# A change to a kernel

A Trainium2 kernel in raw Bass. Each change is traced through the code before it is run; then its result is given, and at the end why.

## The inputs

The reference program's inputs, by name, type and shape:

~~~text
L0_attn_hidden_states: float32 [1, 1024, 512]
L0_attn_Wq_a: float32 [512, 192]
L0_attn_q_a_ln_w: float32 [192]
L0_attn_Wq_b: float32 [192, 6144]
L0_attn_Wkv_a: float32 [512, 128]
L0_attn_kv_a_ln_w: float32 [64]
L0_attn_Wkv_b: float32 [64, 8192]
L0_attn_Wo: float32 [4096, 512]
L0_ffn_gate_w: float32 [1792, 512]
L0_ffn_gate_su: float32 [1792, 4]
L0_ffn_gate_sv: float32 [4, 512]
L0_ffn_up_w: float32 [1792, 512]
L0_ffn_up_su: float32 [1792, 4]
L0_ffn_up_sv: float32 [4, 512]
L0_ffn_down_w: float32 [512, 1792]
L0_ffn_down_su: float32 [512, 4]
L0_ffn_down_sv: float32 [4, 1792]
L1_attn_attn_qkvw: float32 [512, 1536]
L1_attn_attn_qkvb: float32 [1536]
L1_attn_attn_ow: float32 [512, 512]
L1_attn_attn_ob: float32 [512]
L1_ffn_qweight: int32 [512, 512]
L1_ffn_scales: float32 [8192, 1]
L1_ffn_zeros: float32 [8192, 1]
L1_ffn_bias: float32 [512]
~~~

## The kernel

This version passes the check below. Parts that the changes do not touch are left out, as marked.

~~~python
import concourse.bass as bass
from concourse import mybir
from contextlib import ExitStack
F32 = mybir.dt.float32
F32R = mybir.dt.float32r
BF16 = mybir.dt.bfloat16
I32 = mybir.dt.int32
ALU = mybir.AluOpType
ACT = mybir.ActivationFunctionType
AX = mybir.AxisListType
P = 128
S = 1024
D = 512
NT = S // P
ND = D // P
BANK = 512
NHALF = S // BANK
LN_EPS = 1e-5
H = 32
QR, CR = 192, 64
NOPE, ROPE, VD = 128, 64, 128
# ... lines 22 to 30 left out
HD = 16
GROUPS = H // 4
MHA_SCALE = float(HD ** -0.5)
QGROUP = 32
def wait(engine, semaphore, value):
    if isinstance(value, int) and value <= 0:
        return
    engine.wait_ge(semaphore, value)
# ... lines 39 to 47 left out
def norm_block(nc, name, x, hT, ident, project=None, out_dram=None, x_dram=None, scalar_work=None, vector_work=None,
               sync_work=None, projected=None, hT_dram=None):
    with ExitStack() as ctx:
        sem = lambda n: ctx.enter_context(nc.semaphore(f"{name}_{n}"))
        sb = lambda n, s, d=F32: ctx.enter_context(nc.sbuf_tensor(f"{name}_{n}", s, d))
# ... lines 53 to 55 left out
        if hT is not None:
            h_ready, ht_ready, ht_used = sem("h_ready"), sem("ht_ready"), sem("ht_used")
            parts = isinstance(hT, tuple)
# ... lines 59 to 64 left out
        py = [ctx.enter_context(nc.psum_tensor(f"{name}_py{i}", [P, D], F32)) for i in range(2)]
# ... lines 66 to 72 left out
        ahead = int(hT is not None and scalar_work is None)
# ... lines 74 to 96 left out
        def _(act):
# ... lines 98 to 101 left out
            for t in range(NT):
# ... lines 103 to 109 left out
                if hT is not None:
                    act.wait_ge(ht_ready, t + 1)
                    nc.scalar.copy((hT[0] if parts else hT)[:, :, t * P:(t + 1) * P], pt[t % 2][:]
                                   ).then_inc(hT_hi_ready if parts else ht_used, 1)
        @block.vector
        def _(dve):
            done = [0]
            def then(instruction):
                done[0] += 1
                instruction.then_inc(dve_done, 1)
                dve.wait_ge(dve_done, done[0])
# ... lines 121 to 130 left out
            def take_x(t):
                if x_dram is not None:
                    dve.wait_ge(x_in[sum(t >= end for _, end in x_tiles)], 16)
                if project is not None:
                    n = norms * t
                    reciprocal(n)
                    nc.vector.tensor_scalar(yn[:], py[t % 2][:], mv[:, n % 2, 0:1], rstd[:, n % 2:n % 2 + 1],
                                            ALU.subtract, ALU.mult).then_inc(y_used, 1)
# ... lines 139 to 147 left out
            def put_h(t):
                if hT is not None:
# ... lines 150 to 152 left out
                    nc.vector.tensor_scalar(hn[:, t % 2, :], x[:, t, :], mv[:, n % 2, 0:1], rstd[:, n % 2:n % 2 + 1],
                                            ALU.subtract, ALU.mult).then_inc(h_ready, 1)
# ... lines 155 to 201 left out
def front(nc, io, ident, m, pe_scratch, rows_scratch):
    sem = Semaphores(nc, "fr")
    with ExitStack() as ctx:
        sb = lambda n, s, d=F32: ctx.enter_context(nc.sbuf_tensor(f"fr_{n}", s, d))
# ... lines 206 to 213 left out
        raw, qn = sb("raw", [P, NT, QR + CR + ROPE]), sb("qn", [P, NT, QR])
# ... lines 215 to 229 left out
        ps = [ctx.enter_context(nc.psum_tensor(f"fr_ps{i}", [P, BANK], F32)) for i in range(8)]
        pt = [ps[i][:].rearrange("p (k n) -> p k n", k=ND) for i in range(2)]
        down, turn = ps[2:4], ps[4:6]
        pq, turned = ps[0:4], [ps[i][:].rearrange("p (k n) -> p k n", k=4) for i in range(6, 8)]
# ... lines 234 to 247 left out
        half = QR - P
        @block.sync
        def _(sp):
            rows = io["x"].rearrange("(t p) d -> p t d", p=P)
            sp.dma_start(x[:, 0:1, :], rows[:, 0:1, :]).then_inc(x_in[0], 16)
            sp.dma_start(ident[:], io["ident"]).then_inc(ident_in, 16)
            sp.dma_start(x[:, 1:2, :], rows[:, 1:2, :]).then_inc(x_in[1], 16)
            sp.dma_start(w_a[:], io["w_a"]).then_inc(w_a_in, 16)
            for t in range(2, NT, 2):
                sp.dma_start(x[:, t:t + 2, :], rows[:, t:t + 2, :]).then_inc(x_in[1 + t // 2], 16)
# ... lines 258 to 338 left out
        def _(act):
# ... lines 340 to 345 left out
            def take_down(t):
# ... lines 347 to 352 left out
                nc.scalar.copy(raw[:, t, :], down[t % 2][:, 0:QR + CR + ROPE]).then_inc(down_used, 1)
# ... lines 354 to 376 left out
            def take_pe(n):
# ... lines 378 to 381 left out
                nc.scalar.copy(pe_out[:, c % 2, :, tile_of(t)], turned[n % 2]).then_inc(pt_used, 1)
# ... lines 383 to 405 left out
        def _(dve):
            done = [0]
            def then(instruction):
                done[0] += 1
                instruction.then_inc(dve_done, 1)
                dve.wait_ge(dve_done, done[0])
# ... lines 412 to 416 left out
            def put_h(t):
# ... lines 418 to 420 left out
                nc.vector.tensor_scalar(hn[:, t % HN, :], x[:, t, :], mv[:, t, 0:1], ln_rstd[:, t:t + 1],
                                        ALU.subtract, ALU.mult).then_inc(h_ready, 1)
# ... lines 423 to 484 left out
        def _(pool):
            nc.gpsimd.memset(w_pe_lo[half:P, 1, :].bitcast(F32), 0.0).then_inc(pool_done, 1)
            pool.wait_ge(pool_done, 1)
            for n in range(WCUT):
                a, cut = n // (WCUT // 2), H * ROPE // (WCUT // 2)
                rows = slice(0, P if a == 0 else half)
                cols = slice(n % (WCUT // 2) * cut, (n % (WCUT // 2) + 1) * cut)
                pool.wait_ge(w_hi_ready, n + 1)
                nc.gpsimd.tensor_tensor(w_pe_lo[rows, a, cols], w_pe[rows, a, cols], w_pe_hi[rows, a, cols].bitcast(F32),
                                        ALU.subtract).then_inc(w_ready, 1)
# ... lines 495 to 504 left out
def mla_heads(nc, io, ident, m, pe_scratch, r_scratch, a_scratch):
    sem = Semaphores(nc, "mh")
    with ExitStack() as ctx:
        sb = lambda n, s, d=F32: ctx.enter_context(nc.sbuf_tensor(f"mh_{n}", s, d))
# ... lines 509 to 519 left out
        probs = sb("probs", [P, 2, S])
        minus_max = sb("minus_max", [P, 4])
# ... lines 522 to 526 left out
        score_ps = [ctx.enter_context(nc.psum_tensor(f"mh_score{i}", [P, S], F32)) for i in range(2)]
        turn_ps = [ctx.enter_context(nc.psum_tensor(f"mh_turn{i}", [P, 4, P], F32)) for i in range(2)]
        mix_ps = ctx.enter_context(nc.psum_tensor("mh_mix", [P, BANK], F32))
# ... lines 530 to 535 left out
        scores_ready, max_ready, probs_ready = sem("scores_ready"), sem("max_ready"), sem("probs_ready")
# ... lines 537 to 557 left out
        def _(sp):
# ... lines 559 to 565 left out
            def spread_rows(i, half):
# ... lines 567 to 571 left out
                for e in range(2):
                    row = r_scratch[i, half, 4 * e:4 * e + 4, :].rearrange("t q -> (t q)").unsqueeze(0)
                    sp.dma_start(spread[e * CR:(e + 1) * CR, :], row.to_broadcast([CR, BANK])).then_inc(spread_in, 16)
            def store(i, half):
                sp.wait_ge(mix_taken, 2 * i + half + 1)
                tiles = a_scratch[4 * half:4 * half + 4, :, i, :].rearrange("t p q -> p t q")
                sp.dma_start(tiles, mixed[:].rearrange("p (t q) -> p t q", t=4)).then_inc(mixed_out, 16)
# ... lines 579 to 599 left out
        def _(pe):
# ... lines 601 to 622 left out
            def prep_rows(i, half):
                pe.wait_ge(prep_used, row_no(i, half))
                pe.wait_ge(inverse_ready, 2 * i + half + 1)
                nc.tensor.transpose(prep_ps[0:8, 0:P], inverse[:, half, :], ident[:]).then_inc(prep_ready, 1)
            def scores(i, s):
                t, e = divmod(s, 2)
                if s == 0 or s == 8:
                    pe.wait_ge(prep_used, queries_no(i, s // 8) + 1)
                    pe.wait_ge(pe_lo_ready, 4 * i + 2 + s // 4)
                wait(pe, probs_ready, SLOTS * i + s - 1)
                q = slice(t * P, (t + 1) * P)
                for k0, k1, base in score_pieces(t):
                    out, k = score_ps[s % 2][:, base + k0:base + k1], slice(k0, k1)
                    diagonal = k1 == (t + 1) * P
                    nc.tensor.matmul(out, q_hi[:, i % 2, e, q], m["kt_hi"][e][:, k], start=True, stop=False)
                    nc.tensor.matmul(out, q_hi[:, i % 2, e, q], m["kt_lo"][e][:, k], start=False, stop=False)
                    last = nc.tensor.matmul(out, q_lo[:, i % 2, e, q], m["kt_hi"][e][:, k], start=False, stop=not diagonal)
                    if diagonal:
                        last = nc.tensor.matmul(score_ps[s % 2][:, base + k1 - P:base + k1], ident_bf[:], mask[:],
                                                start=False, stop=True)
                last.then_inc(scores_ready, 1)
            def turn(i, s):
                t, e = divmod(s, 2)
                pe.wait_ge(probs_ready, SLOTS * i + s + 1)
                if s >= 8 or e == 0:
                    wait(pe, dve_turned, dve_groups_before(i, s))
                    for j in range(min(t + 1, 4)):
                        last = nc.tensor.transpose(turn_ps[0][:, j, :], probs[:, s % 2, j * P:(j + 1) * P], ident[:])
                    last.then_inc(turns_ready, 1)
                if s >= 8 or e == 1:
                    wait(pe, act_turned, act_groups_before(i, s))
                    for j in range(4 if s >= 8 else 0, t + 1):
                        last = nc.tensor.transpose(turn_ps[1][:, j % 4, :], probs[:, s % 2, j * P:(j + 1) * P], ident[:])
                    last.then_inc(turns_ready, 1)
# ... lines 657 to 715 left out
        def _(act):
# ... lines 717 to 719 left out
            def take_output(i):
                act.wait_ge(prep_ready, output_no(i) + 1)
                nc.scalar.mul(w_hi[:, i, :], prep_ps[:], m["kw2"][:, 0:1]).then_inc(w_out_ready, 1)
            def take_queries(i, half):
                act.wait_ge(prep_ready, queries_no(i, half) + 1)
                for e in range(2):
                    rows = rows_of(e)[0]
                    last = nc.scalar.copy(q_hi[rows, i % 2, e, half_of(half)], prep_ps[rows, :])
                last.then_inc(q_hi_ready, 1)
            def take_rotary(i, e):
                act.wait_ge(pe_in, 16 * (i + 1))
                rows = rows_of(e)[1]
                nc.scalar.copy(q_hi[rows, i % 2, e, :], pe32[rows, :]).then_inc(pe_hi_ready, 1)
# ... lines 733 to 736 left out
            def exp(i, s):
                t, e = divmod(s, 2)
                n = SLOTS * i + s
                act.wait_ge(max_ready, n + 1)
                if n >= 2:
                    act.wait_ge(turns_ready, groups_before(i, s - 1) if s else groups_before(i, 0) - 2)
                base, width = score_pieces(t)[0][2], (t + 1) * P
                nc.scalar.activation(probs[:, s % 2, 0:width], score_ps[s % 2][:, base:base + width], ACT.Exp,
                                     bias=minus_max[:, s % 4:s % 4 + 1],
                                     accum_out=sums[:, i % 2, t // 4, 4 * e + t % 4:4 * e + t % 4 + 1]).then_inc(probs_ready, 1)
            def take_turned(i, s):
                t, e = divmod(s, 2)
                q = slice(t % 4 * P, (t % 4 + 1) * P)
                if s >= 8:
                    act.wait_ge(turns_ready, groups_before(i, s) + 2)
                    wait(act, mix_ready, 2 * i)
                    nc.scalar.copy(high_turned[:, 4:t + 1, e, q], turn_ps[1][:, 0:t - 3, :]).then_inc(act_turned, 1)
                elif e == 1:
                    act.wait_ge(turns_ready, groups_before(i, s) + 1)
                    wait(act, mix_ready, 2 * i - 1)
                    nc.scalar.copy(low_turned[:, 0:t + 1, e, q], turn_ps[1][:, 0:t + 1, :]).then_inc(act_turned, 1)
# ... lines 758 to 788 left out
        def _(dve):
            nc.vector.tensor_copy(mask[:], m["mask"][:]).then_inc(consts, 1)
            nc.vector.tensor_copy(ident_bf[:], ident[:]).then_inc(consts, 1)
# ... lines 792 to 797 left out
            def lower_output(i):
                dve.wait_ge(w_out_ready, i + 1)
                nc.vector.scalar_tensor_tensor(w_lo[:, i, :], prep_ps[:], m["kw2"][:, 0:1], w_hi[:, i, :].bitcast(F32),
                                               ALU.mult, ALU.subtract).then_inc(prep_used, 1)
            def lower_queries(i, half):
                dve.wait_ge(q_hi_ready, 2 * i + half + 1)
                for e in range(2):
                    rows = rows_of(e)[0]
                    place = (rows, i % 2, e, half_of(half))
                    last = nc.vector.tensor_tensor(q_lo[place], prep_ps[rows, :], q_hi[place].bitcast(F32), ALU.subtract)
                last.then_inc(prep_used, 1)
            def take_max(i, s):
                t = s // 2
                dve.wait_ge(scores_ready, SLOTS * i + s + 1)
                base, width = score_pieces(t)[0][2], (t + 1) * P
                nc.vector.reduce_max(minus_max[:, s % 4:s % 4 + 1], score_ps[s % 2][:, base:base + width], AX.X, negate=True
                                     ).then_inc(max_ready, 1)
            def take_turned(i, s):
                t, e = divmod(s, 2)
                q = slice(t % 4 * P, (t % 4 + 1) * P)
                if s >= 8:
                    dve.wait_ge(turns_ready, groups_before(i, s) + 1)
                    wait(dve, mix_ready, 2 * i)
                    nc.vector.tensor_copy(high_turned[:, 0:4, e, q], turn_ps[0][:]).then_inc(dve_turned, 1)
                elif e == 0:
                    dve.wait_ge(turns_ready, groups_before(i, s) + 1)
                    wait(dve, mix_ready, 2 * i - 1)
                    nc.vector.tensor_copy(low_turned[:, 0:t + 1, e, q], turn_ps[0][:, 0:t + 1, :]).then_inc(dve_turned, 1)
            def invert(i, half):
                dve.wait_ge(probs_ready, SLOTS * i + 8 * (half + 1))
# ... lines 828 to 830 left out
            def take_mix(i, half):
# ... lines 832 to 835 left out
                nc.vector.tensor_tensor(mixed[:], mix_ps[:], spread[:], ALU.mult).then_inc(mix_taken, 1)
# ... lines 837 to 872 left out
        def _(pool):
            nc.gpsimd.memset(absorbed_lo[QR - P:P, 1, :].bitcast(F32), 0.0).then_inc(zeroed, 1)
            for i in range(PAIRS):
                pool.wait_ge(pe_hi_ready, 2 * (i + 1))
                for half in range(2):
                    for e in range(2):
                        rows = rows_of(e)[1]
                        place = (rows, i % 2, e, half_of(half))
# ... lines 881 to 890 left out
def mla_output(nc, io, ident, m, a_scratch, x_dram_out, hT_dram, out_dram):
    with ExitStack() as ctx:
        sem = lambda n: ctx.enter_context(nc.semaphore(f"mo_{n}"))
        sb = lambda n, s, d=F32: ctx.enter_context(nc.sbuf_tensor(f"mo_{n}", s, d))
# ... lines 895 to 898 left out
        flat = lambda part, t: part[:, t % 2, :, :].rearrange("p a n -> p (a n)")
# ... lines 900 to 902 left out
        def scalar_work(act, t):
            act.wait_ge(a_loaded[t % 2], 16 * (t // 2 + 1))
            wait(act, used, t - 1)
            nc.scalar.copy(flat(a_hi, t), a_in[:, t % 2, :]).then_inc(a_hi_ready, 1)
# ... lines 907 to 922 left out
def ffn_inner(nc, io, hT_dram, x, d, down_hi, down_lo):
    with ExitStack() as ctx:
        sem = lambda s: ctx.enter_context(nc.semaphore(f"ff_{s}"))
        sb = lambda n, s, dt=F32: ctx.enter_context(nc.sbuf_tensor(f"ff_{n}", s, dt))
# ... lines 927 to 941 left out
        cleared, sides_in, hT_in = sem("cleared"), sem("sides_in"), [sem(f"hT_in{i}") for i in range(NHALF)]
# ... lines 943 to 948 left out
        last = NI // 2 - 1
# ... lines 950 to 958 left out
        def _(pool):
            nc.gpsimd.memset(sides_f[:, RIGHT:SIDES], 0.0).then_inc(cleared, 1)
# ... lines 961 to 963 left out
        def _(sp):
# ... lines 965 to 967 left out
            sp.wait_ge(cleared, 2)
# ... lines 969 to 979 left out
        def _(pe):
            def scales(it, a):
# ... lines 982 to 1002 left out
            pe.wait_ge(hT_ready, NHALF)
# ... lines 1004 to 1042 left out
        def _(dve):
            def scale(it, a):
                dve.wait_ge(w_in[a], 16 * times(it, a))
                wait(dve, scale_ready, it + 1)
                nc.vector.tensor_tensor(w[:, a, :], w[:, a, :], scale_ps[:], ALU.mult).then_inc(scaled, 1)
# ... lines 1048 to 1054 left out
            def join(it, half):
                wait(dve, gated_ready, 2 * it + half + 1)
                wait(dve, up_ready, 2 * it + half + 1)
                nc.vector.tensor_tensor(d[:, bass.ds(it, 1), half_of(half)].rearrange("p a n -> p (a n)"),
                                        gated[:, half, :], up_ps[half][:], ALU.mult).then_inc(d_ready, 1)
            nc.vector.memset(sides_f[:, 0:RIGHT], 0.0).then_inc(cleared, 1)
# ... lines 1061 to 1064 left out
            for half in range(NHALF):
                dve.wait_ge(hT_hi_ready, half + 1)
                nc.vector.tensor_tensor(hT_lo[:, :, half_of(half)], hT[:, :, half_of(half)],
                                        hT_hi[:, :, half_of(half)].bitcast(F32), ALU.subtract).then_inc(hT_ready, 1)
            scale(0, 0)
            lower(0, 0)
            def body(it, a):
                if not is_last(it):
                    scale(it + 1, 1 - a)
                join(it, 0)
                if not is_last(it):
                    lower(it + 1, 1 - a)
                join(it, 1)
            looped(dve, body)
def mha_inputs(nc, io, h, spare, w_hi, w_lo, hi, lo, scratch):
    with ExitStack() as ctx:
        sem = lambda s: ctx.enter_context(nc.semaphore(f"ai_{s}"))
        sb = lambda n, s, dt=F32: ctx.enter_context(nc.sbuf_tensor(f"ai_{n}", s, dt))
# ... lines 1083 to 1086 left out
        ps = [ctx.enter_context(nc.psum_tensor(f"ai_ps{i}", [P, BANK], F32)) for i in range(4)]
# ... lines 1088 to 1092 left out
        NQK = 2 * ND * NHALF
        of = lambda part, c: part[:, ND * c:ND * (c + 1), :]
        @block.sync
        def _(sp):
# ... lines 1097 to 1101 left out
            for n in range(NQK):
                blk, half = divmod(n, NHALF)
                for part, buf, done in ((0, hi, hi_ready), (1, lo, lo_ready)):
                    sp.wait_ge(done, n + 1)
# ... lines 1106 to 1117 left out
        def _(pe):
            for n in range(NQK + NT):
                wait(pe, full_ready, min(n - 3, NQK))
                wait(pe, v_ready, n - 3 - NQK)
                blk, half = divmod(n, NHALF)
# ... lines 1123 to 1134 left out
        def _(act):
# ... lines 1136 to 1140 left out
            for n in range(NQK):
                blk = n // NHALF
# ... lines 1143 to 1146 left out
                nc.scalar.activation(full[:, n % 3, :], ps[n % 4][:], ACT.Identity, bias=bias_qk[:, blk:blk + 1]
                                     ).then_inc(full_ready, 1)
        @block.vector
        def _(dve):
            def lower(c):
                dve.wait_ge(w_hi_ready, c + 1)
                nc.vector.tensor_tensor(of(w_lo, c), w[c], of(w_hi, c).bitcast(F32), ALU.subtract).then_inc(w_ready, 1)
            for v in values:
                nc.vector.memset(v[:, :, HD:2 * HD], 1.0)
            lower(0)
            for n in range(NQK):
                if n in (1, 3):
                    lower((n + 1) // 2)
                dve.wait_ge(full_ready, n + 1)
                if n >= 3:
                    dve.wait_ge(part_out[n % 3], 32 * (n // 3))
                nc.vector.tensor_copy(hi[:, n % 3, :], full[:, n % 3, :]).then_inc(hi_ready, 1)
                dve.wait_ge(hi_ready, n + 1)
                nc.vector.tensor_tensor(lo[:, n % 3, :], full[:, n % 3, :], hi[:, n % 3, :].bitcast(F32), ALU.subtract
                                        ).then_inc(lo_ready, 1)
            dve.wait_ge(bias_in, 32)
            for t in range(NT):
                dve.wait_ge(ready, NQK + t + 1)
                if t >= 2:
                    dve.wait_ge(v_out[t % 2], 16 * (t // 2))
                nc.vector.tensor_tensor(values[t % 2][:, :, 0:HD], ps[(NQK + t) % 4][:].rearrange("p (h r) -> p h r", h=H),
                                        bias_v[:].rearrange("p (h r) -> p h r", h=H), ALU.add).then_inc(v_ready, 1)
def mha_heads(nc, io, ident, scratch, later):
# ... lines 1175 to 1276 stand in the diff
        def _(pool):
            n = [0]
            def then(instruction):
# ... lines 1280 to 1324 stand in the diff
                half, j = divmod(u, NT)
                if u == 0:
                    wait(pe, v_in[a], 16 * (g // DEPTH + 1))
                if j == 0:
# ... lines 1329 to 1379 stand in the diff
                    exp(g, u, 1)
                    if u == 0 and g:
# ... lines 1382 to 1408 stand in the diff
        sb = lambda n, s, dt=F32: ctx.enter_context(nc.sbuf_tensor(f"ar_{n}", s, dt))
        sums, inverse = sb("sums", [H, S]), sb("inverse", [H, S])
        rows_hi, rows_lo = sb("rows_hi", [H, S], F32R), sb("rows_lo", [H, S], F32R)
        select_f, select = sb("select_f", [H, ND, P]), sb("select", [H, ND, P], F32R)
        c = sb("c", [P, ND, S])
        ps = [ctx.enter_context(nc.psum_tensor(f"ar_ps{i}", [P, BANK], F32)) for i in range(4)]
        loads, c_in = sem("loads"), sem("c_in")
        ready, spreads, c_ready, c_hi_ready = (sem(s) for s in ("ready", "spreads", "c_ready", "c_hi_ready"))
        block = ctx.enter_context(nc.Block())
        pieces = [(k, slice(half * BANK, (half + 1) * BANK)) for k in range(ND) for half in range(NHALF)]
        @block.sync
        def _(sp):
            sp.dma_start(sums[:], scratch["ctx"][:, HD, :]).then_inc(loads, 16)
            sp.dma_start(select_f[:], io["select_mha"]).then_inc(loads, 16)
            heads = P // HD
            for k in range(ND):
                for h in range(heads):
                    sp.dma_start(c[h * HD:(h + 1) * HD, k, :], scratch["ctx"][heads * k + h, 0:HD, :]).then_inc(c_in, 16)
        @block.tensor
        def _(pe):
            pe.wait_ge(ready, 4)
            for n, (k, cols) in enumerate(pieces):
                wait(pe, c_ready, n - 3)
                nc.tensor.matmul(ps[n % 4][:], select[:, k, :], rows_hi[:, cols], start=True, stop=False)
                nc.tensor.matmul(ps[n % 4][:], select[:, k, :], rows_lo[:, cols], start=False, stop=True).then_inc(spreads, 1)
        @block.scalar
        def _(act):
# ... lines 1436 to 1443 left out
        def _(dve):
# ... lines 1445 to 1447 left out
            nc.vector.tensor_tensor(rows_lo[:], inverse[:], rows_hi[:].bitcast(F32), ALU.subtract).then_inc(ready, 1)
            dve.wait_ge(c_in, 16 * H)
            def lower(n):
                k, cols = pieces[n]
                dve.wait_ge(c_hi_ready, n + 1)
                nc.vector.tensor_tensor(c_lo[:, k, cols], c[:, k, cols], c_hi[:, k, cols].bitcast(F32), ALU.subtract)
            for n, (k, cols) in enumerate(pieces):
                dve.wait_ge(spreads, n + 1)
                nc.vector.tensor_tensor(c[:, k, cols], c[:, k, cols], ps[n % 4][:], ALU.mult).then_inc(c_ready, 1)
# ... lines 1457 to 1459 left out
def two_layers(nc, io, out_dram, upto=4):
    with ExitStack() as ctx:
        sb = lambda n, s, dt=F32: ctx.enter_context(nc.sbuf_tensor(n, s, dt))
        ident = sb("ident", [P, P])
        x_dram_out = nc.dram_tensor("x_scratch", (S, D), F32, kind="Internal").ap()
        hT_dram = nc.dram_tensor("hT_scratch", (P, ND, S), F32, kind="Internal").ap()
        scratch = {"qk": nc.dram_tensor("qk_scratch", (2, 2 * D, S), F32, kind="Internal").ap(),
                   "rows_01": nc.dram_tensor("rows_01_scratch", (2, 4 * S), F32, kind="Internal").ap(),
                   "ctx": nc.dram_tensor("ctx_scratch", (H, HD + 1, S), F32, kind="Internal").ap(),
                   "v": nc.dram_tensor("v_scratch", (S, H * 2 * HD), F32, kind="Internal").ap()}
        scratch["pe"] = nc.dram_tensor("pe_scratch", (PAIRS, P, S), F32, kind="Internal").ap()
        scratch["inverse"] = nc.dram_tensor("inverse_scratch", (PAIRS, 2, 8, P), F32, kind="Internal").ap()
        scratch["a"] = nc.dram_tensor("a_scratch", (NT, P, PAIRS, P), F32, kind="Internal").ap()
        with ExitStack() as layer:
            sb = lambda n, s, dt=F32: layer.enter_context(nc.sbuf_tensor(n, s, dt))
            m = {"q1_hi": sb("q1_hi", [P, S], F32R), "q1_lo": sb("q1_lo", [P, S], F32R), "q2": sb("q2", [P, S], F32R),
                 "kt_hi": [sb(f"kt_hi{e}", [P, S], F32R) for e in range(2)],
                 "kt_lo": [sb(f"kt_lo{e}", [P, S], F32R) for e in range(2)],
                 "ck": sb("ck", [P, NT, 3 * CR]), "qw1": sb("qw1", [P, 1]), "qw2": sb("qw2", [QR - P, 1]),
                 "kw": sb("kw", [P, 2]), "kw2": sb("kw2", [P, 1]), "mask": sb("mask", [P, P])}
            front(nc, io, ident, m, scratch["pe"], scratch["rows_01"])
# ... lines 1481 to 1483 left out
            mla_heads(nc, io, ident, m, scratch["pe"], scratch["inverse"], scratch["a"])
            mla_output(nc, io, ident, m, scratch["a"], x_dram_out, hT_dram, out_dram if upto == 1 else None)
            if upto == 1:
                return
        x = ctx.enter_context(nc.sbuf_tensor("x", [P, NT, D], F32))
        with ExitStack() as layer:
            sb = lambda n, s, dt=F32: layer.enter_context(nc.sbuf_tensor(n, s, dt))
            d = sb("d", [P, NI, S])
            down_hi, down_lo = sb("down_hi", [P, NI, D], F32R), sb("down_lo", [P, NI, D], F32R)
            ffn_inner(nc, io, hT_dram, x, d, down_hi, down_lo)
            h = (sb("h_hi", [P, ND, S], F32R), sb("h_lo", [P, ND, S], F32R))
# ... lines 1495 to 1499 left out
            def vector_work(dve, t):
                dve.wait_ge(d_hi_ready, t + 1)
                nc.vector.tensor_tensor(d_lo[:, t % 2, :, :], d[:, :, t * P:(t + 1) * P],
                                        d_hi[:, t % 2, :, :].bitcast(F32), ALU.subtract).then_inc(d_lo_ready, 1)
# ... lines 1504 to 1510 left out
            if upto == 2:
                norm_block(nc, "n2", x, None, ident, out_dram=out_dram, **works)
                return
            norm_block(nc, "n2", x, h, ident, **works)
            ring = lambda part: part[:].rearrange("p a k n -> p (a k n)")[:, 0:3 * BANK].rearrange("p (a n) -> p a n", n=BANK)
            mha_inputs(nc, io, h, d, down_hi, down_lo, ring(d_hi), ring(d_lo), scratch)
        with ExitStack() as layer:
            sb = lambda n, s, dt=F32: layer.enter_context(nc.sbuf_tensor(n, s, dt))
            parts = lambda n, shape: [sb(f"{n}_{part}", shape, F32R) for part in ("hi", "lo")]
            later = {"w_out": parts("w_out", [P, ND, D]), "w_lin": parts("w_lin", [P, ND, D]),
# ... lines 1521 to 1540 left out
def layouts(i):
# ... lines 1542 to 1563 left out
    rows = np.arange(P)
# ... lines 1565 to 1587 left out
def kernel(**inputs):
# ... lines 1589 to 1593 left out
    io = {k[3:]: nc.dram_tensor(k, v.shape, mybir.dt.from_np(v.dtype), kind="ExternalInput").ap() for k, v in arrays.items()}
# ... lines 1595 to 1598 left out
~~~

## The check

Each version is built for the chip and then run in the instruction-level simulator with its race detector on. The run must end, and the outputs must be finite and agree with the reference within bounds. A version can fail by a data race, a semaphore race, a deadlock, NaN or inf, wrong values, a read of memory that it has not written, or a refusal by the build. The simulator fills memory that was never written with NaN and refuses most reads of bytes that still belong to an earlier tile. The race detector takes semaphore waits and drains, with what follows from them, as order. Queue order serves between TensorE's matmuls and transposes, except in the row-tile case below; on another engine it does not order a compute instruction's write after an earlier compute instruction's read, whatever the distance. It also counts as data races, when nothing orders them, two engines on one PSUM bank and 32-partition quadrant, reads included; two matmuls from different row tiles of one tiling mode into one bank and quadrant; and two Pool instructions in which different Q7 cores both read or both write the same 16 partitions, the cores being counted from each operand's start partition. A wait on an engine's compute instruction covers its earlier compute instructions. Most reads of SBUF or PSUM bytes last written under another tensor's name are refused, padding included.

## Change 1, to the kernel above

~~~diff
--- before.py
+++ after.py
@@ -1175,102 +1175,96 @@
     with ExitStack() as ctx:
         sem = lambda s: ctx.enter_context(nc.semaphore(f"ah_{s}"))
         sb = lambda n, s, dt=F32: ctx.enter_context(nc.sbuf_tensor(f"ah_{n}", s, dt))
-        MAX_ROW = 3 * HD
+        PARTS = 3 * HD
         DEPTH = 3
-        q_stack = [sb(f"q_stack{i}", [P, 4, S], F32R) for i in range(DEPTH)]
+        NUNIT = NHALF * NT
+        UNITS = GROUPS * NUNIT
+        HALF_MAX = 4 * NT
+        NMAX = NHALF * HALF_MAX
+        TOTAL = NMAX * GROUPS
+        PER_UNIT = NMAX // NUNIT
+        LEAD = 4 * PER_UNIT
+        FIRST = HALF_MAX + 4
+        STACK_DMAS = 12
+        q_stack = [sb(f"q_stack{i}", [P, 2, S], F32R) for i in range(DEPTH)]
         k_stack = [sb(f"k_stack{i}", [P, 2, S], F32R) for i in range(DEPTH)]
         v = [sb(f"v{i}", [P, NT, 4 * 2 * HD]) for i in range(DEPTH)]
         out = sb("out", [P, 2, S])
         raw, codes = sb("raw", [P, ND, D]), sb("codes", [P, ND, D], I32)
         zeros, scales = sb("zeros", [P, ND, D]), sb("scales", [P, ND, D])
         bias_f, ones_f = sb("bias_f", [1, 2, D]), sb("ones_f", [1, P])
-        half_max, row_max = sb("half_max", [P, 2, 4, NT, 2]), sb("row_max", [P, 4 * NT])
-        minus_max = sb("minus_max", [4 * NT, P], F32R)
+        minus_half = sb("minus_half", [P, TOTAL])
+        minus_max = [sb(f"minus_max{i}", [P, 32]) for i in range(NHALF)]
+        rows = [sb(f"rows{i}", [32, P]) for i in range(NHALF)]
         probs = sb("probs", [P, 4, 2 * BANK])
-        ring = [ctx.enter_context(nc.psum_tensor(f"ah_ring{i}", [P, BANK], F32)) for i in range(3)]
+        ring = ctx.enter_context(nc.psum_tensor("ah_ring", [P, 3, BANK], F32))
         score_ps = [ctx.enter_context(nc.psum_tensor(f"ah_score{i}", [P, 2, BANK], F32)) for i in range(2)]
         mix_ps = ctx.enter_context(nc.psum_tensor("ah_mix", [P, BANK], F32))
-        q_clear, k_clear = sem("q_clear"), sem("k_clear")
         ctx_out = [sem(f"ctx_out{i}") for i in range(2)]
         later_in, pool_done = sem("later_in"), sem("pool_done")
         stacks_in = [sem(f"stacks_in{i}") for i in range(DEPTH)]
         v_in = [sem(f"v_in{i}") for i in range(DEPTH)]
-        max_ready, max_taken, row_max_ready, turned, minus_ready, max_row_in = (sem(s) for s in (
-            "max_ready", "max_taken", "row_max_ready", "turned", "minus_ready", "max_row_in"))
+        rows_in = [sem(f"rows_in{i}") for i in range(NHALF)]
+        max_ready, max_taken, cleared, max_joined, rows_ready = (sem(s) for s in (
+            "max_ready", "max_taken", "cleared", "max_joined", "rows_ready"))
         scores_ready, probs_ready, mixed, out_taken = (sem(s) for s in ("scores_ready", "probs_ready", "mixed", "out_taken"))
         block = ctx.enter_context(nc.Block())
-        NUNIT = NHALF * NT
-        NMAX = 4 * NT * 2
-        AHEAD = 3
-        LATE = 4
-        PER_UNIT = NMAX // NUNIT
-        STACK_DMAS = 14
         qk_rows = scratch["qk"].rearrange("part (kind g p c d) s -> part kind g p d c s", kind=2, g=GROUPS, p=2, c=2)
         v_rows = scratch["v"].rearrange("(t p) n -> p t n", p=P)
         rows_01 = scratch["rows_01"].rearrange("n (h s) -> n h s", h=4)
-        def ring_place(g, n):
-            return NMAX * g + n + (g if n >= LATE else max(g - 1, 0))
-        def turn_place(g):
-            return NMAX * (g + 1) + g + (LATE if g + 1 < GROUPS else 0)
-        def free_place(pe, place):
-            if place < 0:
-                return
-            for g in range(GROUPS):
-                if turn_place(g) == place:
-                    pe.wait_ge(minus_ready, g + 1)
-                    return
-            turns = sum(turn_place(g) < place for g in range(GROUPS))
-            pe.wait_ge(max_taken, place - turns + 1)
+        stack_rows = lambda p, count: slice(64 * p, 64 * p + count)
+        def reductions_before(m):
+            return 2 * (m // 3) + (m % 3 + 1) // 2
         @block.sync
         def _(sp):
             def load(g):
                 a = g % DEPTH
                 wait(sp, scores_ready, 2 * NUNIT * (g - DEPTH + 1))
                 for p in range(2):
-                    for kind, stack, parts in ((0, q_stack[a][:, 2 * p:2 * p + 2, :], (0, 0, 1)), (1, k_stack[a][:], (0, 1, 0))):
+                    for kind, stack, parts in ((0, q_stack[a], (0, 0, 1)), (1, k_stack[a], (0, 1, 0))):
                         for n, part in enumerate(parts):
                             sp.dma_start(stack[64 * p + n * HD:64 * p + (n + 1) * HD, :, :].bitcast(F32),
                                          qk_rows[part, kind, g, p]).then_inc(stacks_in[a], 16)
-                    row = 64 * p + MAX_ROW
-                    sp.dma_start(q_stack[a][row:row + 1, 2 * p:2 * p + 2, :].bitcast(F32), rows_01[0:1, 0:2]
-                                 ).then_inc(stacks_in[a], 16)
                 wait(sp, mixed, NUNIT * (g - DEPTH + 1))
                 sp.dma_start(v[a][:], v_rows[:, :, 4 * g * 2 * HD:4 * (g + 1) * 2 * HD]).then_inc(v_in[a], 16)
             def put_ones(a):
                 for p in range(2):
-                    row = 64 * p + MAX_ROW
+                    row = 64 * p + PARTS
                     sp.dma_start(k_stack[a][row:row + 1, :, :].bitcast(F32), rows_01[1:2, 0:2]).then_inc(stacks_in[a], 16)
-            def put_max(g):
-                a = g % DEPTH
-                wait(sp, minus_ready, g + 1)
-                for p in range(2):
-                    row = 64 * p + MAX_ROW
-                    sp.dma_start(q_stack[a][row:row + 1, 2 * p:2 * p + 2, :].rearrange("p h (t q) -> p (h t) q", q=P).bitcast(F32),
-                                 minus_max[2 * NT * p:2 * NT * (p + 1), :].bitcast(F32)).then_inc(max_row_in, 16)
+            def put_max(g, half):
+                sp.wait_ge(rows_ready, NHALF * g + half + 1)
+                for head in range(4):
+                    p, c = divmod(head, 2)
+                    row = 64 * p + PARTS
+                    sp.dma_start(q_stack[g % DEPTH][row:row + 1, c, half * BANK:(half + 1) * BANK].bitcast(F32),
+                                 rows[half][4 * head:4 * head + 4, :]).then_inc(rows_in[half], 16)
             def store(g):
                 wait(sp, out_taken, NHALF * (g + 1))
                 for n in range(4):
                     sp.dma_start(scratch["ctx"][4 * g + n, :, :], out[32 * n:32 * n + HD + 1, g % 2, :]).then_inc(ctx_out[g % 2], 16)
             for g in range(DEPTH):
-                sp.wait_ge(q_clear, g + 1)
-                sp.wait_ge(k_clear, g + 1)
                 put_ones(g)
                 load(g)
             for dst, src in ((raw, io["o_w"]), (codes, io["qweight"].rearrange("(k p) o -> p k o", p=P)),
                              (bias_f, io["biases"]), (ones_f, io["ones"])):
                 sp.dma_start(dst[:], src).then_inc(later_in, 16)
+            put_max(0, 0)
             for dst, src in ((zeros, io["zeros"]), (scales, io["scales"])):
                 grouped = src.rearrange("(k g) o -> g k o", g=P // QGROUP)
                 for n in range(P // QGROUP):
                     sp.dma_start(dst[n * QGROUP:(n + 1) * QGROUP, :, :],
                                  grouped[n:n + 1, :, :].to_broadcast([QGROUP, ND, D])).then_inc(later_in, 16)
-            put_max(0)
+            put_max(0, 1)
             for g in range(GROUPS):
                 if g + 1 < GROUPS:
-                    put_max(g + 1)
+                    put_max(g + 1, 0)
+                if g:
+                    store(g - 1)
+                if g + 1 < GROUPS:
+                    put_max(g + 1, 1)
                 if g + DEPTH < GROUPS:
                     load(g + DEPTH)
-                store(g)
+            store(GROUPS - 1)
             for a in range(2):
                 sp.wait_ge(ctx_out[a], 64 * GROUPS // 2)
         @block.gpsimd
@@ -1280,45 +1274,47 @@
                 n[0] += 1
                 instruction.then_inc(pool_done, 1)
                 pool.wait_ge(pool_done, n[0])
-            for i in range(DEPTH):
-                nc.gpsimd.memset(k_stack[i][:].bitcast(F32), 0.0).then_inc(k_clear, 1)
             pool.wait_ge(later_in, 16 * (4 + 2 * P // QGROUP))
             nc.gpsimd.tensor_copy(later["ones"][:], ones_f[:])
             then(nc.gpsimd.tensor_copy(later["bias"][0][:], bias_f[:]))
             nc.gpsimd.tensor_tensor(later["bias"][1][:], bias_f[:], later["bias"][0][:].bitcast(F32), ALU.subtract)
-            then(nc.gpsimd.tensor_copy(later["w_out"][0][:], raw[:]))
-            then(nc.gpsimd.tensor_tensor(later["w_out"][1][:], raw[:], later["w_out"][0][:].bitcast(F32), ALU.subtract))
-            then(nc.gpsimd.tensor_copy(raw[:], codes[:]))
-            then(nc.gpsimd.tensor_tensor(raw[:], raw[:], zeros[:], ALU.subtract))
-            then(nc.gpsimd.tensor_tensor(raw[:], raw[:], scales[:], ALU.mult))
-            then(nc.gpsimd.tensor_copy(later["w_lin"][0][:], raw[:]))
-            nc.gpsimd.tensor_tensor(later["w_lin"][1][:], raw[:], later["w_lin"][0][:].bitcast(F32), ALU.subtract)
+            for k in range(ND):
+                then(nc.gpsimd.tensor_copy(later["w_out"][0][:, k, :], raw[:, k, :]))
+                then(nc.gpsimd.tensor_tensor(later["w_out"][1][:, k, :], raw[:, k, :], later["w_out"][0][:, k, :].bitcast(F32),
+                                             ALU.subtract))
+                then(nc.gpsimd.tensor_copy(raw[:, k, :], codes[:, k, :]))
+                then(nc.gpsimd.tensor_tensor(raw[:, k, :], raw[:, k, :], zeros[:, k, :], ALU.subtract))
+                then(nc.gpsimd.tensor_tensor(raw[:, k, :], raw[:, k, :], scales[:, k, :], ALU.mult))
+                then(nc.gpsimd.tensor_copy(later["w_lin"][0][:, k, :], raw[:, k, :]))
+                nc.gpsimd.tensor_tensor(later["w_lin"][1][:, k, :], raw[:, k, :], later["w_lin"][0][:, k, :].bitcast(F32),
+                                        ALU.subtract)
         @block.tensor
         def _(pe):
-            def maximum(g, n):
+            def maximum(m):
+                g, n = divmod(m, NMAX)
+                t, c, half, p = n // 8, n // 4 % 2, n // 2 % 2, n % 2
                 a = g % DEPTH
-                t, head, half = n // 8, n // 2 % 4, n % 2
-                place = ring_place(g, n)
                 if n == 0:
-                    wait(pe, stacks_in[a], 16 * (STACK_DMAS * (g // DEPTH + 1) + 2))
-                free_place(pe, place - 3)
-                nc.tensor.matmul(ring[place % 3][:], q_stack[a][:, head, t * P:(t + 1) * P],
-                                 k_stack[a][:, head % 2, half * BANK:(half + 1) * BANK], start=True, stop=True
-                                 ).then_inc(max_ready, 1)
-            def turn_max(g):
-                place = turn_place(g)
-                free_place(pe, place - 3)
-                wait(pe, row_max_ready, g + 1)
-                nc.tensor.transpose(ring[place % 3][0:4 * NT, 0:P], row_max[:], ident[:]).then_inc(turned, 1)
-            def scores(g, u, pair):
+                    pe.wait_ge(stacks_in[a], 16 * (STACK_DMAS * (g // DEPTH + 1) + 2))
+                return nc.tensor.matmul(ring[:, m % 3, :], q_stack[a][stack_rows(p, PARTS), c, t * P:(t + 1) * P],
+                                        k_stack[a][stack_rows(p, PARTS), c, half * BANK:(half + 1) * BANK], start=True, stop=True)
+            def two_maxima(m):
+                wait(pe, max_taken, reductions_before(m - 3) + 1)
+                maximum(m)
+                maximum(m + 1).then_inc(max_ready, 1)
+            def one_maximum(m):
+                wait(pe, max_taken, reductions_before(m - 3) + 1)
+                maximum(m).then_inc(max_ready, 1)
+            def scores(g, u, c):
                 a = g % DEPTH
                 half, j = divmod(u, NT)
-                if u == 0 and pair == 0:
-                    wait(pe, max_row_in, 32 * (g + 1))
-                wait(pe, probs_ready, 2 * (NUNIT * g + u) + pair - 1)
-                for e in range(2):
-                    last = nc.tensor.matmul(score_ps[pair][:, e, :], k_stack[a][:, e, j * P:(j + 1) * P],
-                                            q_stack[a][:, 2 * pair + e, half * BANK:(half + 1) * BANK], start=True, stop=True)
+                if j == 0 and c == 0:
+                    pe.wait_ge(rows_in[half], 16 * 4 * (g + 1))
+                wait(pe, probs_ready, 2 * (NUNIT * g + u) + c - 1)
+                for p in range(2):
+                    rows = stack_rows(p, PARTS + 1)
+                    last = nc.tensor.matmul(score_ps[c][:, p, :], k_stack[a][rows, c, j * P:(j + 1) * P],
+                                            q_stack[a][rows, c, half * BANK:(half + 1) * BANK], start=True, stop=True)
                 last.then_inc(scores_ready, 1)
             def mix(g, u):
                 a = g % DEPTH
@@ -1329,51 +1325,46 @@
                     wait(pe, out_taken, NHALF * g + half)
                 wait(pe, probs_ready, 2 * (NUNIT * g + u + 1))
                 for head in range(4):
+                    p, c = divmod(head, 2)
                     rows = slice(32 * head, 32 * head + 32)
-                    last = nc.tensor.matmul(mix_ps[rows, :], v[a][:, j, rows],
-                                            probs[:, 2 * (u % 2) + head // 2, (head % 2) * BANK:(head % 2 + 1) * BANK],
+                    last = nc.tensor.matmul(mix_ps[rows, :], v[a][:, j, rows], probs[:, 2 * (u % 2) + c, p * BANK:(p + 1) * BANK],
                                             start=j == 0, stop=j == NT - 1)
                 last.then_inc(mixed, 1)
             done = [0]
             def maxima(upto):
-                while done[0] < min(upto, NMAX * GROUPS):
-                    g, n = divmod(done[0], NMAX)
-                    maximum(g, n)
-                    if n == LATE - 1 and g:
-                        turn_max(g - 1)
-                    done[0] += 1
-            maxima(NMAX + LATE)
+                while done[0] < min(upto, TOTAL):
+                    if done[0] % 3 == 0:
+                        two_maxima(done[0])
+                        done[0] += 2
+                    else:
+                        one_maximum(done[0])
+                        done[0] += 1
+            maxima(FIRST)
             for g in range(GROUPS):
                 for u in range(NUNIT):
-                    ahead = PER_UNIT * (NUNIT * (g + 1) + min(u + AHEAD, u * (NUNIT + AHEAD) // NUNIT + 1 if g == 0 else NUNIT + AHEAD))
+                    n = NUNIT * g + u
+                    upto = min(FIRST + 7 * n, HALF_MAX + LEAD + PER_UNIT * n)
                     scores(g, u, 0)
-                    maxima(ahead + 1)
+                    maxima(upto + 2)
                     scores(g, u, 1)
-                    maxima(ahead + 2)
+                    maxima(upto + 3)
                     if u:
                         mix(g, u - 1)
                     elif g:
                         mix(g - 1, NUNIT - 1)
-                    maxima(ahead + PER_UNIT)
-                    if g == GROUPS - 2 and u == NUNIT - AHEAD:
-                        turn_max(GROUPS - 1)
+                    maxima(upto + 7 if n < 4 else upto + 4)
             mix(GROUPS - 1, NUNIT - 1)
         @block.scalar
         def _(act):
-            def take_turned(g):
-                wait(act, turned, g + 1)
-                wait(act, max_row_in, 32 * g)
-                nc.scalar.mul(minus_max[:], ring[turn_place(g) % 3][0:4 * NT, 0:P], -1.0).then_inc(minus_ready, 1)
             def take_out(g, half):
                 wait(act, mixed, NUNIT * g + NT * (half + 1))
                 wait(act, ctx_out[g % 2], 64 * (g // 2))
                 nc.scalar.copy(out[:, g % 2, half * BANK:(half + 1) * BANK], mix_ps[:]).then_inc(out_taken, 1)
-            def exp(g, u, pair):
-                wait(act, scores_ready, 2 * (NUNIT * g + u) + pair + 1)
+            def exp(g, u, c):
+                wait(act, scores_ready, 2 * (NUNIT * g + u) + c + 1)
                 wait(act, mixed, NUNIT * g + u - 1)
-                nc.scalar.activation(probs[:, 2 * (u % 2) + pair, :], score_ps[pair][:].rearrange("p e n -> p (e n)"),
+                nc.scalar.activation(probs[:, 2 * (u % 2) + c, :], score_ps[c][:].rearrange("p e n -> p (e n)"),
                                      ACT.Exp, scale=MHA_SCALE).then_inc(probs_ready, 1)
-            take_turned(0)
             for g in range(GROUPS):
                 for u in range(NUNIT):
                     exp(g, u, 0)
@@ -1382,27 +1373,50 @@
                         take_out(g - 1, 1)
                     if u == NT:
                         take_out(g, 0)
-                    if u == NUNIT - AHEAD and g + 1 < GROUPS:
-                        take_turned(g + 1)
             take_out(GROUPS - 1, 1)
         @block.vector
         def _(dve):
-            for i in range(DEPTH):
-                nc.vector.memset(q_stack[i][:].bitcast(F32), 0.0).then_inc(q_clear, 1)
-            def take_max(g, n):
-                t, head, half = n // 8, n // 2 % 4, n % 2
-                wait(dve, max_ready, NMAX * g + n + 1)
-                nc.vector.reduce_max(half_max[:, g % 2, head, t, half:half + 1], ring[ring_place(g, n) % 3][:], AX.X
-                                     ).then_inc(max_taken, 1)
-            def join_max(g):
-                wait(dve, turned, g)
-                wait(dve, max_taken, NMAX * (g + 1))
-                flat = half_max[:, g % 2].rearrange("p h t two -> p (h t) two")
-                nc.vector.tensor_tensor(row_max[:], flat[:, :, 0], flat[:, :, 1], ALU.max).then_inc(row_max_ready, 1)
-            for g in range(GROUPS):
-                for n in range(NMAX):
-                    take_max(g, n)
-                join_max(g)
+            def take_two(m):
+                dve.wait_ge(max_ready, reductions_before(m) + 1)
+                nc.vector.reduce_max(minus_half[:, m:m + 2], ring[:, 0:2, :], AX.X, negate=True).then_inc(max_taken, 1)
+            def take_one(m):
+                dve.wait_ge(max_ready, reductions_before(m) + 1)
+                nc.vector.reduce_max(minus_half[:, m:m + 1], ring[:, 2, :], AX.X, negate=True).then_inc(max_taken, 1)
+            def join(b):
+                half = b % NHALF
+                if b < NHALF:
+                    dve.wait_ge(cleared, NHALF)
+                dve.wait_ge(max_taken, reductions_before(HALF_MAX * (b + 1) - 1) + 1)
+                wait(dve, rows_ready, b - 1)
+                halves = minus_half[:, HALF_MAX * b:HALF_MAX * (b + 1)].rearrange("q (t c two p) -> q t c two p", c=2, two=2, p=2)
+                nc.vector.tensor_tensor(minus_max[half][:, 0:16].rearrange("q (p c t) -> q t c p", p=2, c=2),
+                                        halves[:, :, :, 0, :], halves[:, :, :, 1, :], ALU.min).then_inc(max_joined, 1)
+            def turn(b):
+                half = b % NHALF
+                dve.wait_ge(max_joined, b + 1)
+                wait(dve, rows_in[half], 16 * 4 * (b // NHALF))
+                for k in range(4):
+                    quarter = slice(32 * k, 32 * k + 32)
+                    last = nc.vector.transpose(rows[half][:, quarter], minus_max[half][quarter, :])
+                last.then_inc(rows_ready, 1)
+            for half in range(NHALF):
+                nc.vector.memset(minus_max[half][:], 0.0).then_inc(cleared, 1)
+            m, joined, turned = 0, 0, 0
+            while m < TOTAL:
+                if m % 3 == 0:
+                    take_two(m)
+                    m += 2
+                else:
+                    take_one(m)
+                    m += 1
+                if turned < joined:
+                    turn(turned)
+                    turned += 1
+                if m - 2 >= HALF_MAX * (joined + 1):
+                    join(joined)
+                    joined += 1
+            join(joined)
+            turn(joined)
 def mha_ratios(nc, io, scratch, c_hi, c_lo):
     with ExitStack() as ctx:
         sem = lambda s: ctx.enter_context(nc.semaphore(f"ar_{s}"))
~~~

### Trace

1. Hunks in order.
 - Constants: PARTS = 48, NUNIT = 16, HALF_MAX = 32, NMAX = 64, TOTAL = 512, PER_UNIT = 4, LEAD = 16, FIRST = 36, STACK_DMAS = 12.
 - Buffers: `q_stack` halves to [P, 2, S]. `minus_half`, two `minus_max` and two `rows` replace `half_max`, `row_max` and the old `minus_max`. `ring` becomes one three-bank PSUM tensor.
 - Semaphores: `rows_in`, `cleared`, `max_joined` and `rows_ready` come in; `q_clear`, `k_clear`, `turned`, `minus_ready`, `row_max_ready` and `max_row_in` go.
 - Helpers: `reductions_before` replaces the place functions.
 - Sync: 12 loads per group, and `put_max` per half.
 - Pool: the stack memsets go, and the weight work runs per `k`.
 - Tensor: matmuls over 48 or 49 rows, and two or one maxima per reduction.
 - Scalar: `take_turned` goes.
 - Vector: `take_two`, `take_one`, `join`, `turn`.

2. PSUM space and banks. Ring has 3 banks, scores have 2 × 2 and mix has 1, which makes 8. SBUF shrinks, since `q_stack` loses 24 KiB per partition against about 3.5 KiB of additions, so a sum is not needed.

3. Are unwritten stack rows read now that the memsets are gone? `stack_rows(p, PARTS)` is 0:48 or 64:112, filled by three 16-row loads. `stack_rows(p, PARTS + 1)` adds row 48 or 112: in k by `put_ones`, in q by `put_max`. Each slot has 12 loads plus 2 ones, and `16 * (STACK_DMAS * (g // DEPTH + 1) + 2)` gives 224 for group 0, matching all 14. Rows 49 to 63 are never read. No unwritten read here.

4. Do different row tiles meet in one bank? In `maximum`, p is `n % 2`, so m = 0 goes to bank 0 from row 0, m = 1 to bank 1 from row 64, m = 2 to bank 2. m = 3 comes back to bank 0 from row 64, but `two_maxima(3)` waits `max_taken` for `reductions_before(0) + 1` = 1, the reduction that read banks 0 and 1. m = 5 waits for `reductions_before(2) + 1` = 2, which is take_one(2). In `scores`, p picks bank `score_ps[c][:, p, :]`, so each bank always has the same row tile. The banks are kept apart.

5. Vector waits on maxima. The tensor engine increments `max_ready` once for m = 0, 1 and once for m = 2. take_two(0) waits 1; take_one(2) waits `reductions_before(2) + 1` = 2; take_two(3) waits 3. take_two(510) waits 2·170 + 0 + 1 = 341. The tensor side issues 170 full triples (340 increments) and two_maxima(510) as the 341st. These agree.

6. `reductions_before` at remainder 1. For m = 1 it gives (1 + 1)//2 = 1, although m = 1 belongs to reduction index 0 along with m = 0. Adding 1 then asks for one reduction too many. The take and ring uses only pass remainders 0 and 2. `join` passes `HALF_MAX * (b + 1) - 1`: b = 0 gives 31, remainder 1; b = 1 gives 63, remainder 0; b = 2 gives 95, remainder 2. So `join` does meet remainder 1.

7. Is the excess harmless at b = 0? `join(0)` waits `reductions_before(31) + 1` = 20 + 1 + 1 = 22. The loop joins when `m - 2 >= 32`: m passes 33 (difference 31, no), then 35 after take_two(33). By then 23 reductions have been issued. 22 is met, and the wait covers m = 31. The lag of two in the loop absorbs it for b = 0.

8. A middle trip, b = 3: argument 127, remainder 1, wait 2·42 + 1 + 1 = 86. The join needs m ≥ 130: m = 129 fails and m = 131 after take_two(129) passes, with 87 reductions issued. Met. b = 12 has argument 415, remainder 1, wait 2·138 + 2 = 278; m ≥ 418 is reached at 419 after take_two(417), with 279 issued. Met.

9. The last trip, b = 15. In the loop it would need m ≥ 514, but m stops at 512. b = 14 needs m ≥ 482, so it is joined in the loop, and `joined` is 15 on exit. The trailing `join(joined)` is join(15). Its argument is 511 = 3·170 + 1, so the wait is 2·170 + 1 + 1 = 342. The reductions issued are 340 for m = 0 to 509 plus take_two(510), after which m = 512 ends the loop: 341. The only increments of `max_taken` are in `take_two` and `take_one`. `dve.wait_ge(max_taken, 342)` can never be met.

10. What follows. turn(15) never runs, so `rows_ready` stays at 15. SP's `put_max(7, 1)` waits `NHALF * 7 + 1 + 1` = 16 and stops. The tensor engine at g = 7, j = 0 of half 1 waits `rows_in[1]` for 64·8 = 512 and has 448. The scalar engine then starves too. The run cannot end.

11. Does an earlier hang come first? `scores(0, 0, 0)` needs turn(0), which follows take_one(35) (m = 36). `maxima(FIRST)` issues m = 0 to 35, exactly enough. Half 1 needs turn(1) after take_two(66), so 68 maxima; at n = 7 `upto` is min(85, 76) = 76. Group 1 at n = 16 needs 99; at n = 15 `upto` is 108. The early waits are met.

12. Could a race be reported first? `rows[half]` is rewritten by `turn(b)` only after `rows_in[half]` reaches 64·(b // 2), all earlier DMAs. `minus_max[half]` is rewritten after `rows_ready` ≥ b - 1, that is turn(b - 2). `turn` waits on `max_joined`. The zeros in columns 16 to 31 are covered by `cleared` in the first two joins. `put_max` for g + 3 writes row 48 after `load(g + 3)` has waited for group g's scores. Each one is ordered.

13. Pool per `k`: every rewrite of `raw[:, k, :]` follows a `then`, and the unwaited last subtraction only reads slices that the next `k` leaves alone. Ordered.

14. Operands. The vector transposes are 32 × 32 SBUF blocks with one input each, so the two-input quadrant hazard that the Trainium skill's VectorE page describes does not arise. The one-row destination in `put_max` has 512 elements, as has its 4 × 128 source. `reduce_max` over `ring[:, 0:2, :]` gives two columns. Nothing illegal stands out.

15. Weighing. The only fault found is certain on every schedule: the last join waits for 342 reductions where 341 exist. No earlier race, unwritten read or refusal was found in the printed lines. The forecast is a hang near the end of the attention heads.

Verdict before the run: it deadlocks (chance of passing: 3 in 100).

### Result

The version deadlocked.

~~~text
DeadlockException: Deadlock detected!
simulate(): machine quiescent with 5 timeline(s) still parked — deadlock:
  The program has branches, so an instruction said to be still to come may never run.
  Core 0: DVE is stuck at I-16323 (EventSemaphore, just before kernel.py:1392): ah_max_taken (Sem175) is 341 and must be >= 342. Everything found on this core that adds to it has run; DVE I-16321 (TensorReduce, kernel.py:1381) is the last in program order.
  Core 0: PE is stuck at I-14599 (EventSemaphore, just before kernel.py:1316): ah_rows_in1 (Sem173) is 448 and must be >= 512. SP I-12312 (DMACopy, kernel.py:1239) would add 16, but SP is stuck at it; 3 more instructions would add to it.
  Core 0: PL is stuck at I-16345 (EventSemaphore, just after kernel.py:1289): barrier_Pool_Activation_PE_DVE_SP_gather (Sem96) is 0 and must be >= 4. SP I-16342 (Drain, just before kernel.py:1435) would add 1, but comes 14 instructions after I-12312, where SP is stuck; 15 more instructions would add to it.
  Core 0: ACT is stuck at I-15450 (EventSemaphore, just before kernel.py:1366): ah_scores_ready (Sem179) is 240 and must be >= 241. PE I-14601 (Matmult, kernel.py:1316) would add 1, but comes 2 instructions after I-14599, where PE is stuck; 15 more instructions would add to it.
  Core 0: SP is stuck at I-12312 (DMACopy, kernel.py:1239): ah_rows_ready (Sem178) is 15 and must be >= 16. DVE I-16330 (StreamTranspose, kernel.py:1400) would add 1, but comes 6 instructions after I-16323, where DVE is stuck.
~~~

## Trying a fix

Steps 6 and 9 found it: DVE waits for `ah_max_taken` 342, the total is 341, and the other four engines starve behind it. `reductions_before` must return zero extra at remainder 1. Mending the helper cures every join; skipping or lowering one wait would leave the wrong count.

~~~diff
--- before.py
+++ after.py
@@ -1215,5 +1215,5 @@
         stack_rows = lambda p, count: slice(64 * p, 64 * p + count)
         def reductions_before(m):
-            return 2 * (m // 3) + (m % 3 + 1) // 2
+            return 2 * (m // 3) + m % 3 // 2
         @block.sync
         def _(sp):
~~~

Remainders 0, 1 and 2 now give 0, 0 and 1, so `join(15)` waits for 341, which `take_two(510)` supplies. All other callers pass remainder 0 or 2 and keep their counts. Joins at remainder 1 wait for exactly the reduction that holds their last maximum. `turn(15)` then brings `rows_ready` to 16. The remaining risk is a race or value fault in the last half, or in a later phase, that the hang hid. Chance of passing: 88 in 100.

The patched version passed the check.

The run confirms that the hang is gone and that no second fault stood behind it in the simulator; the patched version was not run on a chip. The patch cures the fault: the joins at remainder 1 now ask for one reduction fewer, the one that holds their last maximum, and the other waits keep their counts. No overlap and no part of the change is given up. The printed lines show no other place to mend.

## Why change 1 failed

A target for `max_taken` has to be at least the index of the reduction holding the last maximum needed, plus one, and no more than the increments that can come without the waiting code; for `join(15)` both bounds are 341. m and m − 1 share that index when m % 3 is 1. This comes from the code's counts. Before the change each maximum had its own reduction, so `NMAX * (g + 1)` was exact. A chip would hang too: the debugging page of the Trainium skill lists unsatisfiable semaphore waits as a cause of hangs (not run).

The trace in hindsight. The forecast of a hang was right. Step 9 decided it, on the remainder found in step 6, and step 10's chain matches the message. The failing run shows that the earlier joins are met, as steps 7, 8 and 11 worked out: every reduction ran and 15 turns finished. The orderings in steps 12 and 13 are not settled by the failing run alone; the patched version, which keeps those lines, passed the check.

To carry over. When a semaphore target comes from an index formula over reductions of uneven width, evaluate it at every remainder its callers pass and compare the last target with the total of increments. Slack in a loop can hide an extra count until the tail.
